# A change to a kernel

A Trainium2 kernel in Tile. Each change is traced through the code before it is run; then its result is given, and at the end why.

## The inputs

The reference program's inputs, by name, type and shape:

~~~text
x: float32 [8, 256, 1024]
ctx_4096: float32 [8, 256, 1024]
mask_BxSxS2_ff1: float32 [8, 256, 256]
g_xattn: float32 [2]
g_ffn: float32 [2]
L0_ffn_W: float32 [1024, 1024]
L0_ffn_b: float32 [1024]
L0_ffn_A: float32 [64, 1024]
L0_ffn_B: float32 [1024, 64]
L0_ffn_gate_w: float32 [4, 1024]
L0_ffn_gate_b: float32 [4]
L1_xattn_wq: float32 [1024, 4096]
L1_xattn_wk: float32 [1024, 1024]
L1_xattn_wv: float32 [1024, 1024]
L1_xattn_wo: float32 [4096, 1024]
L1_ffn_W_base: float32 [1024, 1024]
L1_ffn_b_base: float32 [1024]
L1_ffn_enc0: float32 [32, 1024]
L1_ffn_enc1: float32 [8, 1024]
L1_ffn_coefs0: float32 [3, 1024, 32]
L1_ffn_coefs1: float32 [3, 1024, 8]
L1_ffn_mask0: bool [3, 1024, 32]
L1_ffn_mask1: bool [3, 1024, 8]
~~~

## The kernel

This version passes the check below. Parts that the changes do not touch are left out, as marked.

~~~python
import math
from contextlib import ExitStack
import numpy as np
import concourse.bass as bass
import concourse.tile as tile
from concourse import mybir
from concourse._compat import with_exitstack
from concourse.masks import make_identity
F32 = mybir.dt.float32
U8 = mybir.dt.uint8
AF = mybir.ActivationFunctionType
ALU = mybir.AluOpType
AX = mybir.AxisListType
PSUM = bass.MemoryType.PSUM
P = 128
B, S, D = 8, 256, 1024
KC = D // P
NPASS = 2
BP = B // NPASS
TT = BP * S // P
HALF = 512
N_Q, N_KV = 32, 8
GROUP = N_Q // N_KV
DH = 128
# ... lines 25 to 30 stand in the diff
@with_exitstack
def flamingo_kernel(ctx: ExitStack, tc: tile.TileContext, a: dict, out: bass.AP):
    nc = tc.nc
# ... lines 34 to 39 stand in the diff
    nc.vector.memset(eps, EPS)
# ... lines 41 to 48 stand in the diff
    tg = const.tile([P, 2, 2], F32, name="tg")
    nc.scalar.activation(tg, gates, AF.Tanh)
    tg_x = [tg[:, i, 0:1] for i in range(2)]
# ... lines 52 to 65 stand in the diff
                nc.sync.dma_start(co[:, e], a["coefs"][e].rearrange("(c p) r -> p c r", p=P))
                nc.sync.dma_start(mk[:, e], a["cmask"][e].rearrange("(c p) r -> p c r", p=P))
            mf = fp.tile([P, 3, KC, R1], F32, name="mf")
            nc.vector.tensor_copy(mf, mk)
            nc.vector.tensor_mul(co, co, mf)
# ... lines 71 to 92 stand in the diff
        rstd = stats.tile([P, TT], F32, tag="rstd", name="rstd")
        for i, xt in enumerate(tiles):
            st = stats.tile([P, 2, 6], F32, tag="st", name="st")
            for h in range(2):
                nc.vector.bn_stats(st[:, h, :], xt[:, h * HALF : (h + 1) * HALF])
            nc.vector.bn_aggr(mv[:, i, :], st.rearrange("p a b -> p (a b)"))
        nc.scalar.activation(rstd[:, :n], mv[:, :n, 1], AF.Sqrt, bias=eps)
        nc.vector.reciprocal(rstd[:, :n], rstd[:, :n])
        return mv, rstd
    def normed(dst, xt, mv, rstd, i):
        nc.vector.tensor_scalar(
            dst, xt, mv[:, i, 0:1], rstd[:, i : i + 1], ALU.subtract, ALU.mult
        )
    def transposed(dst, src, psum, tag):
        for q in range(KC // 4):
            pt = psum.tile([P, 4, P], F32, tag=tag, name="pt")
            for k in range(4):
                c = q * 4 + k
                nc.tensor.transpose(pt[:, k, :], src[:, c * P : (c + 1) * P], ident)
# ... lines 112 to 268 stand in the diff
            tc.tile_pool(name="f0_t", bufs=2, space=PSUM) as ps_t,
            tc.tile_pool(name="f0_s", bufs=2, space=PSUM) as ps_s,
            tc.tile_pool(name="f0_o", bufs=4, space=PSUM) as ps_o,
        ):
            mv, rstd = norm_stats(xt)
            def prepare(t):
                xn = w2.tile([P, D], F32, tag="xn", name="xn")
                normed(xn, xt[t], mv, rstd, t)
                xnT = w2.tile([P, KC, P], F32, tag="xnT", name="xnT")
                transposed(xnT, xn, ps_t, "t")
                pa = ps_s.tile([P, R0 + NG], F32, tag="s", name="pa")
                for c in range(KC):
                    nc.tensor.matmul(
                        pa, xnT[:, c, :], ag[:, c, :], start=(c == 0), stop=(c == KC - 1)
                    )
                sc = w2.tile([P, NG], F32, tag="sc", name="sc")
                nc.vector.tensor_add(sc, pa[:, R0 : R0 + NG], gate_b)
                best = w2.tile([P, 1], F32, tag="best", name="best")
# ... lines 287 to 289 left out
                past = w2.tile([P, NG - 1], F32, tag="past", name="past")
                nc.vector.tensor_scalar(past, sc[:, 0 : NG - 1], best, None, ALU.is_lt)
                xa = w2.tile([P, R0 + 1], F32, tag="xa", name="xa")
                nc.vector.memset(xa[:, R0 : R0 + 1], 1.0)
                nc.vector.tensor_copy(xa[:, 0:8], pa[:, 0:8])
                for i in range(NG - 1):
                    r = slice(8 << i, 16 << i)
                    nc.vector.tensor_scalar(xa[:, r], pa[:, r], past[:, i : i + 1], None, ALU.mult)
                px = ps_s.tile([R0 + 1, P], F32, tag="s", name="px")
                nc.tensor.transpose(px, xa, ident)
                xaT = w2.tile([R0 + 1, P], F32, tag="xaT", name="xaT")
                nc.scalar.copy(xaT, px)
                return xnT, xaT
            def project(t, xnT, xaT):
                for h in range(2):
                    cols = slice(h * HALF, (h + 1) * HALF)
                    po = ps_o.tile([P, HALF], F32, tag="o", name="po")
                    for c in range(KC):
                        nc.tensor.matmul(
                            po, xnT[:, c, :], w0[c][:, cols], start=(c == 0), stop=False
                        )
                    nc.tensor.matmul(po, xaT, bl[:, cols], start=False, stop=True)
                    residual(xt[t][:, cols], po, tg_f[0])
            pending = None
            for t in range(TT):
                got = prepare(t)
                if pending is not None:
                    project(*pending)
                pending = (t, *got)
            project(*pending)
    def rope(dst, ps, cos, sin, pool):
        H = P // 2
        t0 = pool.tile([P, HALF], F32, tag="rope0", name="rope0", bufs=1)
        t1 = pool.tile([P, HALF], F32, tag="rope1", name="rope1", bufs=1)
        two = lambda t: t.rearrange("p (b s) -> p b s", b=2)
        tab = lambda t: t.unsqueeze(1).to_broadcast([t.shape[0], 2, S])
        nc.vector.tensor_mul(two(t0), two(ps), tab(cos))
# ... lines 327 to 366 stand in the diff
                tc.tile_pool(name="at_n", bufs=2) as w2,
                tc.tile_pool(name="at_nt", bufs=4, space=PSUM) as ps_t,
            ):
                mv, rstd = norm_stats(xt)
                for t in range(TT):
                    xn = w2.tile([P, D], F32, tag="xn", name="xn")
                    normed(xn, xt[t], mv, rstd, t)
                    transposed(xnT[:, t], xn, ps_t, "t")
            with (
                tc.tile_pool(name="at1", bufs=1) as w1,
                tc.tile_pool(name="at2", bufs=2) as w2,
                tc.tile_pool(name="at_mm", bufs=2, space=PSUM) as ps_mm,
                tc.tile_pool(name="at_sc", bufs=2, space=PSUM) as ps_sc,
                tc.tile_pool(name="at_wt", bufs=2, space=PSUM) as ps_wt,
                tc.tile_pool(name="at_av", bufs=2, space=PSUM) as ps_av,
            ):
                tab = w1.tile([P, 2, S], F32, name="tab")
                nc.sync.dma_start(tab, a["rope_q"])
                keep = []
                for b in range(BP):
                    mf = w2.tile([P, 2, S], F32, tag="s", name="mf", bufs=4)
                    nc.sync.dma_start(
                        mf, a["mask"][p * BP + b].rearrange("(i p) k -> p i k", p=P)
                    )
                    kb = w1.tile([P, 2, S], U8, name=f"keep{b}")
# ... lines 392 to 400 stand in the diff
                        wo[h] = w2.tile([P, D], F32, tag="wo", name="wo", bufs=GROUP)
                        nc.sync.dma_start(wo[h], a["wo"][h * DH : (h + 1) * DH, :])
                    ps = ps_mm.tile([P, HALF], F32, tag="mm", name="ps_q")
                    for c in range(KC):
                        nc.tensor.matmul(
                            ps,
                            wq[h][:, c, :],
                            xnT[:, n * 4 : (n + 1) * 4, c, :],
                            start=(c == 0),
                            stop=(c == KC - 1),
                        )
                    qT = w2.tile([P, HALF], F32, tag="qT", name="qT")
                    rope(qT, ps, tab[:, 0, :], tab[:, 1, :], w1)
                    return qT
                def scores(g, n, j, qT):
                    got = []
                    for bb in range(2):
                        b = n * 2 + bb
                        ps = ps_sc.tile([P, 2, S], F32, tag="sc", name="ps_s")
                        for i in range(2):
                            q0 = bb * S + i * P
# ... lines 422 to 428 stand in the diff
                        s = w2.tile([P, 2, S], F32, tag="s", name="s", bufs=4)
                        nc.gpsimd.memset(s, MASKED)
                        nc.vector.copy_predicated(s, keep[b], ps)
                        nmx = stats.tile([P, 2], F32, tag="nmx", name="nmx", bufs=4)
                        nc.vector.tensor_reduce(nmx, s, AX.X, ALU.max, negate=True)
                        tot = stats.tile([P, 2], F32, tag="tot", name="tot", bufs=4)
                        for i in range(2):
                            nc.scalar.activation(
                                s[:, i, :],
                                s[:, i, :],
                                AF.Exp,
                                bias=nmx[:, i : i + 1],
                                accum_out=tot[:, i : i + 1],
                            )
                        nc.vector.reciprocal(tot, tot)
                        for i in range(2):
                            nc.vector.tensor_scalar(
                                s[:, i, :], s[:, i, :], tot[:, i : i + 1], None, ALU.mult
                            )
                        got.append(s)
                    return got
                def values(g, n, j, got):
                    av = ps_av.tile([P, HALF], F32, tag="av", name="av")
                    for bb in range(2):
                        b = n * 2 + bb
                        pt = ps_wt.tile([P, 2, S], F32, tag="wt", name="pt")
                        for c in range(2):
                            for i in range(2):
                                nc.tensor.transpose(
                                    pt[:, c, i * P : (i + 1) * P],
                                    got[bb][:, i, c * P : (c + 1) * P],
                                    ident,
                                )
                        wT = w2.tile([P, 2, S], F32, tag="wT", name="wT")
                        nc.scalar.copy(wT, pt)
# ... lines 464 to 470 stand in the diff
                            )
                    oT = w2.tile([P, HALF], F32, tag="oT", name="oT", bufs=GROUP + 1)
                    nc.scalar.copy(oT, av)
                    return oT
                def project(g, n, oTs):
                    for t in range(4):
                        for h in range(2):
                            cols = slice(h * HALF, (h + 1) * HALF)
                            po = ps_mm.tile([P, HALF], F32, tag="mm", name="po")
                            for j in range(GROUP):
                                nc.tensor.matmul(
                                    po,
                                    oTs[j][:, t * P : (t + 1) * P],
                                    wo[g * GROUP + j][:, cols],
                                    start=(j == 0),
                                    stop=(j == GROUP - 1),
                                )
                            residual(xt[n * 4 + t][:, cols], po, tg_x[1])
                oTs = []
                def finish(item, got):
                    oTs.append(values(*item, got))
                    if len(oTs) == GROUP:
                        project(item[0], item[1], oTs)
# ... lines 494 to 496 left out
                for k, item in enumerate(items):
                    following = queries(*items[k + 1]) if k + 1 < len(items) else None
                    got = scores(*item, qT)
                    if before is not None:
                        finish(*before)
                    before = item, got
                    qT = following
                finish(*before)
    def fourier_ffn(p, xt):
# ... lines 506 to 521 stand in the diff
                xn = w2.tile([P, D], F32, tag="xn", name="xn")
# ... lines 523 to 546 stand in the diff
            pending = None
            for t in range(TT):
                got = prepare(t)
                if pending is not None:
                    project(*pending)
                pending = (t, *got)
            project(*pending)
    for p in range(NPASS):
        xt = []
        for t in range(TT):
            x = xpool.tile([P, D], F32, tag="x", name="x")
# ... lines 558 to 619 stand in the diff
    c["rope_q"] = tab / math.sqrt(DH)
    k = np.arange(1, D // 2)
    n = np.arange(D)
    th = 2 * np.pi * ((k[:, None] * n[None, :]) % D).astype(f64) / D
    four = np.empty((D, D), f64)
    four[0] = 1.0 / math.sqrt(D)
    four[1 : D - 1 : 2] = math.sqrt(2.0 / D) * np.cos(th)
    four[2:D:2] = math.sqrt(2.0 / D) * np.sin(th)
    four[D - 1] = np.where(n % 2 == 0, 1.0, -1.0) / math.sqrt(D)
    c["fourier"] = four
# ... lines 630 to 640 stand in the diff
        "w0": i["L0_ffn_W"].T,
        "ag": rows(np.concatenate([i["L0_ffn_A"], i["L0_ffn_gate_w"]], 0).T),
        "bl": np.concatenate([i["L0_ffn_B"].T, i["L0_ffn_b"][None, :]], 0),
        "gate_b": i["L0_ffn_gate_b"],
        "wq": i["L1_xattn_wq"].reshape(KC, P, N_Q, DH).transpose(2, 1, 0, 3),
        "wk": i["L1_xattn_wk"].reshape(KC, P, N_KV, DH).transpose(2, 1, 0, 3),
# ... lines 647 to 654 stand in the diff
def kernel(**inputs):
    import concourse.bacc as bacc
    from concourse.bass_utils import run_bass_kernel_spmd
    nc = bacc.Bacc("TRN2", target_bir_lowering=False, num_devices=1)
    given = _layout({n: np.asarray(v) for n, v in inputs.items()}) | _constants()
    arrays, args = {}, {}
    for name, v in given.items():
        v = np.ascontiguousarray(v)
# ... lines 663 to 666 left out
    out = nc.dram_tensor("out_dram", (B * S, D), F32, kind="ExternalOutput").ap()
# ... lines 668 to 670 left out
    return r.results[0]["out_dram"].reshape(B, S, D)
~~~

## The check

Each version is built for the chip and then run in the instruction-level simulator with its race detector on. The run must end, and the outputs must be finite and agree with the reference within bounds. A version can fail by a data race, a semaphore race, a deadlock, NaN or inf, wrong values, a read of memory that it has not written, or a refusal by the build. The simulator fills memory that was never written with NaN and refuses most reads of bytes that still belong to an earlier tile. Tile gives a tile its slot at its first write; tiles of one tag take their slots in the order in which the code first writes them, while other ready work may be reordered; a deadlock over slots is found when the kernel is built. The race detector takes semaphore waits and drains, with what follows from them, as order. Queue order serves between TensorE's matmuls and transposes, except in the row-tile case below; on another engine it does not order a compute instruction's write after an earlier compute instruction's read, whatever the distance. It also counts as data races, when nothing orders them, two engines on one PSUM bank and 32-partition quadrant, reads included; two matmuls from different row tiles of one tiling mode into one bank and quadrant; and two Pool instructions in which different Q7 cores both read or both write the same 16 partitions, the cores being counted from each operand's start partition. A wait on an engine's compute instruction covers its earlier compute instructions. Most reads of SBUF or PSUM bytes last written under another tensor's name are refused, padding included.

## Change 1, to the kernel above

~~~diff
--- before.py
+++ after.py
@@ -25,6 +25,7 @@
 R0 = 64
 NG = 4
 R1 = 40
+NB = 512
 EPS = 1e-5
 NEG = -3.0e38
 MASKED = -1.0e9
@@ -34,6 +35,7 @@
     const = ctx.enter_context(tc.tile_pool(name="const", bufs=1))
     xpool = ctx.enter_context(tc.tile_pool(name="x", bufs=TT))
     stats = ctx.enter_context(tc.tile_pool(name="stats", bufs=2))
+    dram = ctx.enter_context(tc.tile_pool(name="dram", bufs=1, space=bass.MemoryType.DRAM))
     ident = const.tile([P, P], F32, name="ident")
     make_identity(nc, ident)
     eps = const.tile([P, 1], F32, name="eps")
@@ -41,8 +43,6 @@
     pair = const.tile([P, 1], F32, name="pair")
     nc.vector.memset(pair, 1.0)
     nc.vector.memset(pair[0:1, :], 0.0)
-    npair = const.tile([P, 1], F32, name="npair")
-    nc.vector.tensor_scalar(npair, pair, -1.0, None, ALU.mult)
     gates = const.tile([P, 2, 2], F32, name="gates")
     nc.sync.dma_start(gates[:, :, 0], a["g_xattn"].partition_broadcast(P))
     nc.sync.dma_start(gates[:, :, 1], a["g_ffn"].partition_broadcast(P))
@@ -52,14 +52,18 @@
     tg_f = [tg[:, i, 1:2] for i in range(2)]
     gate_b = const.tile([P, NG], F32, name="gate_b")
     nc.sync.dma_start(gate_b, a["gate_b"].partition_broadcast(P))
-    dec = const.tile([R1 + 1, D], F32, name="dec")
-    def fold_decoder():
+    bias1 = const.tile([P, D], F32, name="bias1")
+    nc.sync.dma_start(bias1, a["b1"].partition_broadcast(P))
+    nc.vector.tensor_scalar(bias1, bias1, tg_f[1], None, ALU.mult)
+    kT_d = dram.tile([N_KV, P, B * S], F32, name="kT_d")
+    v_d = dram.tile([B * S, N_KV * DH], F32, name="v_d")
+    w1_d = dram.tile([D, D], F32, name="w1_d")
+    def fold_last_layer():
         with (
             tc.tile_pool(name="fold1", bufs=1) as fp,
-            tc.tile_pool(name="fold", bufs=3) as fp3,
-            tc.tile_pool(name="fold_ps", bufs=1, space=PSUM) as fps,
+            tc.tile_pool(name="fold", bufs=2) as fp2,
+            tc.tile_pool(name="fold_ps", bufs=2, space=PSUM) as fps,
         ):
-            nc.sync.dma_start(dec[R1 : R1 + 1, :], a["b1"])
             co = fp.tile([P, 3, KC, R1], F32, name="co")
             mk = fp.tile([P, 3, KC, R1], U8, name="mk")
             for e in range(3):
@@ -71,22 +75,30 @@
             ws = fp.tile([P, KC, R1], F32, name="ws")
             nc.vector.tensor_add(ws, co[:, 0], co[:, 1])
             nc.vector.tensor_add(ws, ws, co[:, 2])
-            acc = [fps.tile([R1, HALF], F32, name=f"acc{h}") for h in range(2)]
+            encr = fp.tile([R1, D], F32, name="encr")
+            nc.sync.dma_start(encr, a["encr"])
+            dec = fp.tile([R1, D], F32, name="dec")
+            for h in range(2):
+                cols = slice(h * HALF, (h + 1) * HALF)
+                acc = fps.tile([P, HALF], F32, tag="fold", name="acc")
+                for c in range(KC):
+                    ft = fp2.tile([P, HALF], F32, tag="ft", name="ft")
+                    nc.sync.dma_start(ft, a["fourier"][c * P : (c + 1) * P, cols])
+                    nc.tensor.matmul(
+                        acc[0:R1, :], ws[:, c, :], ft, start=(c == 0), stop=(c == KC - 1)
+                    )
+                nc.scalar.activation(dec[:, cols], acc[0:R1, :], AF.Copy, scale=0.5)
             for c in range(KC):
-                ft = fp3.tile([P, D], F32, name="ft")
-                nc.sync.dma_start(ft, a["fourier"][c * P : (c + 1) * P, :])
+                wt = fp2.tile([P, D], F32, tag="wt", name="w1in")
+                nc.sync.dma_start(wt, a["w1"][c * P : (c + 1) * P, :])
                 for h in range(2):
+                    cols = slice(h * HALF, (h + 1) * HALF)
+                    acc = fps.tile([P, HALF], F32, tag="fold", name="acc")
                     nc.tensor.matmul(
-                        acc[h],
-                        ws[:, c, :],
-                        ft[:, h * HALF : (h + 1) * HALF],
-                        start=(c == 0),
-                        stop=(c == KC - 1),
+                        acc, encr[:, c * P : (c + 1) * P], dec[:, cols], start=True, stop=True
                     )
-            for h in range(2):
-                nc.scalar.activation(
-                    dec[0:R1, h * HALF : (h + 1) * HALF], acc[h], AF.Copy, scale=0.5
-                )
+                    nc.vector.tensor_add(wt[:, cols], wt[:, cols], acc)
+                nc.sync.dma_start(w1_d[c * P : (c + 1) * P, :], wt)
     def norm_stats(tiles):
         n = len(tiles)
         mv = stats.tile([P, TT, 2], F32, tag="mv", name="mv")
@@ -112,157 +124,133 @@
             nc.scalar.copy(dst[:, q * 4 : q * 4 + 4, :], pt)
     def residual(xs, ps, g):
         nc.vector.scalar_tensor_tensor(xs, ps, g, xs, ALU.mult, ALU.add)
-    def autocorrelation(p, xt):
-        with (
-            tc.tile_pool(name="ac1", bufs=1) as c1,
-            tc.tile_pool(name="ac2", bufs=2) as w2,
-            tc.tile_pool(name="acw", bufs=8) as w8,
-            tc.tile_pool(name="ac_dft", bufs=4, space=PSUM) as ps_dft,
-            tc.tile_pool(name="ac_cor", bufs=2, space=PSUM) as ps_cor,
-            tc.tile_pool(name="ac_out", bufs=2, space=PSUM) as ps_out,
-        ):
-            fwd = c1.tile([P, 2, 2 * P], F32, name="fwd")
-            nc.sync.dma_start(fwd, a["dft_fwd"])
-            inv = c1.tile([P, 2, S], F32, name="inv")
-            nc.sync.dma_start(inv, a["dft_inv"])
-            wodd = c1.tile([P, 2, 2 * P], F32, name="wodd")
-            nc.sync.dma_start(wodd, a["odd_w"])
-            vodd = c1.tile([P, 2, 2 * P], F32, name="vodd")
-            nc.sync.dma_start(vodd, a["odd_v"])
-            inv2 = c1.tile([P, 4, S], F32, name="inv2")
-            nc.sync.dma_start(inv2, a["lag_inv"])
-            mv, rstd = norm_stats(xt)
-            batch = {}
-            def dft(mat, src, cols):
-                res = []
-                for part in range(2):
-                    ps = ps_dft.tile([P, HALF], F32, tag="dft", name="dft")
-                    for s in range(2):
-                        nc.tensor.matmul(
-                            ps,
-                            mat[:, s, part * P : (part + 1) * P],
-                            src[:, s, cols],
-                            start=(s == 0),
-                            stop=(s == 1),
-                        )
-                    res.append(ps)
-                return res
-            def sb(tag):
-                return w2.tile([P, HALF], F32, tag=tag, name=tag)
-            def correlate(b, h):
-                cols = slice(h * HALF, (h + 1) * HALF)
-                if h == 0:
-                    cn = w2.tile([P, 2, D], F32, tag="cn", name="cn")
-                    r0 = (p * BP + b) * S
-                    nc.sync.dma_start(
-                        cn, a["ctx"][r0 : r0 + S, :].rearrange("(s p) d -> p s d", p=P)
+    def autocorrelation(p, xt, pools):
+        c1, w1, w2, ps_dft, ps_cor, ps_out = pools
+        mats = c1.tile([P, 4, P], F32, name="mats")
+        nc.sync.dma_start(mats, a["dft"])
+        inv = c1.tile([P, 2, S], F32, name="inv")
+        nc.sync.dma_start(inv, a["dft_inv"])
+        inv2 = c1.tile([P, 4, S], F32, name="inv2")
+        nc.sync.dma_start(inv2, a["lag_inv"])
+        CE, SE, CO, SO = (mats[:, i, :] for i in range(4))
+        xs = list(xt)
+        for b in range(BP):
+            xr = w1.tile([P, D], F32, tag="xr", name="xr", bufs=BP)
+            r0 = (p * BP + b) * P
+            nc.sync.dma_start(xr, a["xr"][r0 : r0 + P, :])
+            xs[b * 2 + 1] = xr
+        mv, rstd = norm_stats(xs)
+        def dft(mat, src):
+            ps = ps_dft.tile([P, HALF], F32, tag="dft", name="dft")
+            nc.tensor.matmul(ps, mat, src, start=True, stop=True)
+            return ps
+        def sb(tag):
+            return w2.tile([P, HALF], F32, tag=tag, name=tag)
+        def products(r_ps, i_ps, r, i, rn, re, im, flip):
+            m0, m1 = w1.tile([P, HALF], F32, tag="m0", name="m0"), sb("m1")
+            m2, m3 = w1.tile([P, HALF], F32, tag="m2", name="m2"), sb("m3")
+            nc.vector.tensor_mul(m0, r_ps, r)
+            nc.vector.tensor_mul(m1, r_ps, i)
+            nc.vector.tensor_mul(m2, i_ps, i)
+            nc.vector.tensor_mul(m3, i_ps, rn)
+            nc.gpsimd.tensor_add(re, m0, m2)
+            if flip:
+                nc.gpsimd.tensor_sub(im, m1, m3)
+            else:
+                nc.gpsimd.tensor_sub(im, m3, m1)
+        def correlate(b, h):
+            cols = slice(h * HALF, (h + 1) * HALF)
+            r0 = (p * BP + b) * S
+            cn = w2.tile([P, 2, HALF], F32, tag="cn", name="cn")
+            nc.sync.dma_start(
+                cn, a["ctx"][r0 : r0 + S, cols].rearrange("(s p) d -> p s d", p=P)
+            )
+            end = w2.tile([P, HALF], F32, tag="end", name="end")
+            nc.sync.dma_start(end, a["ctx"][r0 + P, cols].partition_broadcast(P))
+            xn = w1.tile([P, 2, HALF], F32, tag="xn", name="xn")
+            for s in range(2):
+                normed(xn[:, s, :], xs[b * 2 + s][:, cols], mv, rstd, b * 2 + s)
+            qe, qo, ke, ko = sb("qe"), sb("qo"), sb("ke"), sb("ko")
+            nc.gpsimd.tensor_add(ke, cn[:, 0, :], cn[:, 1, :])
+            nc.gpsimd.tensor_sub(ko, cn[:, 0, :], cn[:, 1, :])
+            nc.gpsimd.tensor_add(qe, xn[:, 0, :], xn[:, 1, :])
+            nc.gpsimd.tensor_sub(qo, xn[:, 0, :], xn[:, 1, :])
+            nc.vector.scalar_tensor_tensor(ke, end, -2.0, ke, ALU.mult, ALU.add)
+            kr_ps, ki_ps = dft(CE, ke), dft(SE, ko)
+            kr, ki, kn = sb("kr"), sb("ki"), sb("kn")
+            nc.scalar.copy(kr, kr_ps)
+            nc.scalar.copy(kn, kr_ps)
+            nc.scalar.activation(ki, ki_ps, AF.Copy, scale=pair)
+            nc.scalar.copy(kn[0:1, :], ki_ps[0:1, :])
+            qr_ps, qi_ps = dft(CE, qe), dft(SE, qo)
+            re, im = sb("re"), sb("im")
+            products(qr_ps, qi_ps, kr, ki, kn, re, im, False)
+            vr_ps, vi_ps = dft(CO, ko), dft(SO, ke)
+            vr, vi = sb("vr"), sb("vi")
+            nc.scalar.copy(vr, vr_ps)
+            nc.scalar.copy(vi, vi_ps)
+            nc.vector.scalar_tensor_tensor(
+                kr[0:1, :], end[0:1, :], 2.0 * S, kr[0:1, :], ALU.mult, ALU.add
+            )
+            w = w2.tile([P, 4, S], F32, tag="w", name="w")
+            for c in range(4):
+                ch = slice(c * P, (c + 1) * P)
+                cor = ps_cor.tile([P, S], F32, tag="cor", name="cor")
+                nc.tensor.matmul(cor, re[:, ch], inv[:, 0, :], start=True, stop=False)
+                nc.tensor.matmul(cor, im[:, ch], inv[:, 1, :], start=False, stop=True)
+                top = w2.tile([P, 16], F32, tag="top", name="top", bufs=4)
+                left = w2.tile([P, S], F32, tag="left", name="left")
+                took = w2.tile([P, S], F32, tag="took", name="took")
+                nc.vector.max(top[:, 0:8], cor)
+                nc.vector.match_replace(left, top[:, 0:8], cor, NEG)
+                nc.vector.max(top[:, 8:16], left)
+                nc.vector.memset(top[:, 11:16], NEG)
+                nc.vector.match_replace(took, top[:, 8:16], left, NEG)
+                neg = w2.tile([P, 1], F32, tag="neg", name="neg", bufs=4)
+                nc.vector.tensor_scalar(neg, top[:, 0:1], -1.0, None, ALU.mult)
+                ex = w2.tile([P, S], F32, tag="ex", name="ex")
+                nc.scalar.activation(ex, cor, AF.Exp, bias=neg)
+                tot = w2.tile([P, 1], F32, tag="tot", name="tot", bufs=4)
+                nc.vector.scalar_tensor_tensor(
+                    w[:, c, :], took, NEG, ex, ALU.is_equal, ALU.mult, accum_out=tot
+                )
+                nc.vector.reciprocal(tot, tot)
+                nc.scalar.activation(w[:, c, :], w[:, c, :], AF.Copy, scale=tot)
+            we = w1.tile([P, 4, P], F32, tag="we", name="we")
+            wo = w1.tile([P, 4, P], F32, tag="wo", name="wo")
+            nc.gpsimd.tensor_add(we, w[:, :, 0:P], w[:, :, P:S])
+            nc.gpsimd.tensor_sub(wo, w[:, :, 0:P], w[:, :, P:S])
+            return kr, ki, kn, vr, vi, we, wo
+        def aggregate(b, h, kr, ki, kn, vr, vi, we, wo):
+            cols = slice(h * HALF, (h + 1) * HALF)
+            wt = []
+            for t, src in enumerate((we, wo)):
+                pt = ps_out.tile([P, HALF], F32, tag="out", name="pt")
+                for c in range(4):
+                    nc.tensor.transpose(pt[:, c * P : (c + 1) * P], src[:, c, :], ident)
+                wt.append(w1.tile([P, HALF], F32, tag=f"wt{t}", name=f"wt{t}"))
+                nc.scalar.copy(wt[t], pt)
+            wr_ps, wi_ps = dft(CE, wt[0]), dft(SE, wt[1])
+            er, ei = sb("re"), sb("im")
+            products(wr_ps, wi_ps, kr, ki, kn, er, ei, True)
+            wr_ps, wi_ps = dft(CO, wt[1]), dft(SO, wt[0])
+            odr, odi = sb("odr"), sb("odi")
+            products(wr_ps, wi_ps, vr, vi, vr, odr, odi, True)
+            for l in range(2):
+                po = ps_out.tile([P, HALF], F32, tag="out", name="po")
+                for k, sp in enumerate((er, ei, odr, odi)):
+                    nc.tensor.matmul(
+                        po, inv2[:, k, l * P : (l + 1) * P], sp, start=(k == 0), stop=(k == 3)
                     )
-                    last = w2.tile([1, D], F32, tag="last", name="last")
-                    nc.sync.dma_start(last, a["ctx"][r0 + S - 1 : r0 + S, :])
-                    xn = w2.tile([P, 2, D], F32, tag="xn", name="xn")
-                    for s in range(2):
-                        normed(xn[:, s, :], xt[b * 2 + s], mv, rstd, b * 2 + s)
-                    batch[b] = cn, last, xn
-                cn, last, xn = batch[b]
-                kr_ps, ki_ps = dft(fwd, cn, cols)
-                kr, ki, kn = sb("kr"), sb("ki"), sb("kn")
-                nc.scalar.copy(ki, ki_ps)
-                nc.scalar.copy(kr, kr_ps)
-                nc.scalar.copy(kn, kr_ps)
-                nc.vector.tensor_copy(kn[0:1, :], ki[0:1, :])
-                qr_ps, qi_ps = dft(fwd, xn, cols)
-                m0, m1, m2, m3 = sb("m0"), sb("m1"), sb("m2"), sb("m3")
-                re, im = sb("re"), sb("im")
-                nc.vector.tensor_mul(m0, qr_ps, kr)
-                nc.vector.tensor_mul(m1, qr_ps, ki)
-                nc.vector.tensor_mul(m2, qi_ps, ki)
-                nc.vector.tensor_mul(m3, qi_ps, kn)
-                nc.vector.scalar_tensor_tensor(re, m2, pair, m0, ALU.mult, ALU.add)
-                nc.vector.scalar_tensor_tensor(im, m1, npair, m3, ALU.mult, ALU.add)
-                vr_ps, vi_ps = dft(vodd, cn, cols)
-                vr, vi = sb("vr"), sb("vi")
-                nc.scalar.copy(vr, vr_ps)
-                nc.scalar.copy(vi, vi_ps)
-                nc.vector.scalar_tensor_tensor(
-                    kr[0:1, :], last[:, cols], float(S), kr[0:1, :], ALU.mult, ALU.add
-                )
-                weights = []
-                for c in range(4):
-                    ch = slice(c * P, (c + 1) * P)
-                    cor = ps_cor.tile([P, S], F32, tag="cor", name="cor")
-                    nc.tensor.matmul(cor, re[:, ch], inv[:, 0, :], start=True, stop=False)
-                    nc.tensor.matmul(cor, im[:, ch], inv[:, 1, :], start=False, stop=True)
-                    top = w8.tile([P, 16], F32, tag="top", name="top")
-                    left = w2.tile([P, S], F32, tag="left", name="left")
-                    took = w2.tile([P, S], F32, tag="took", name="took")
-                    nc.vector.max(top[:, 0:8], cor)
-                    nc.vector.match_replace(left, top[:, 0:8], cor, NEG)
-                    nc.vector.max(top[:, 8:16], left)
-                    nc.vector.memset(top[:, 11:16], NEG)
-                    nc.vector.match_replace(took, top[:, 8:16], left, NEG)
-                    neg = w8.tile([P, 1], F32, tag="neg", name="neg")
-                    nc.vector.tensor_scalar(neg, top[:, 0:1], -1.0, None, ALU.mult)
-                    ex = w2.tile([P, S], F32, tag="ex", name="ex")
-                    nc.scalar.activation(ex, cor, AF.Exp, bias=neg)
-                    w = w8.tile([P, S], F32, tag="w", name="w")
-                    tot = w8.tile([P, 1], F32, tag="tot", name="tot")
-                    nc.vector.scalar_tensor_tensor(
-                        w, took, NEG, ex, ALU.is_equal, ALU.mult, accum_out=tot
-                    )
-                    nc.vector.reciprocal(tot, tot)
-                    nc.scalar.activation(w, w, AF.Copy, scale=tot)
-                    weights.append(w)
-                return kr, ki, kn, vr, vi, weights
-            def aggregate(b, h, kr, ki, kn, vr, vi, weights):
-                cols = slice(h * HALF, (h + 1) * HALF)
-                wt = w2.tile([P, 2, HALF], F32, tag="wt", name="wt")
-                for t in range(2):
-                    pt = ps_out.tile([P, HALF], F32, tag="out", name="pt")
-                    for c in range(4):
-                        nc.tensor.transpose(
-                            pt[:, c * P : (c + 1) * P],
-                            weights[c][:, t * P : (t + 1) * P],
-                            ident,
-                        )
-                    nc.scalar.copy(wt[:, t, :], pt)
-                every = slice(0, HALF)
-                wr_ps, wi_ps = dft(fwd, wt, every)
-                m0, m1, m2, m3 = sb("m0"), sb("m1"), sb("m2"), sb("m3")
-                er, ei = sb("re"), sb("im")
-                nc.vector.tensor_mul(m0, wr_ps, kr)
-                nc.vector.tensor_mul(m1, wr_ps, ki)
-                nc.vector.tensor_mul(m2, wi_ps, ki)
-                nc.vector.tensor_mul(m3, wi_ps, kn)
-                nc.vector.scalar_tensor_tensor(er, m2, pair, m0, ALU.mult, ALU.add)
-                nc.vector.scalar_tensor_tensor(ei, m1, npair, m3, ALU.mult, ALU.add)
-                wr_ps, wi_ps = dft(wodd, wt, every)
-                m0, m1, m2, m3 = sb("m0"), sb("m1"), sb("m2"), sb("m3")
-                odr, odi = sb("odr"), sb("odi")
-                nc.vector.tensor_mul(m0, wr_ps, vr)
-                nc.vector.tensor_mul(m1, wr_ps, vi)
-                nc.vector.tensor_mul(m2, wi_ps, vi)
-                nc.vector.tensor_mul(m3, wi_ps, vr)
-                nc.gpsimd.tensor_add(odr, m2, m0)
-                nc.gpsimd.tensor_sub(odi, m1, m3)
-                for l in range(2):
-                    po = ps_out.tile([P, HALF], F32, tag="out", name="po")
-                    for k, sp in enumerate((er, ei, odr, odi)):
-                        nc.tensor.matmul(
-                            po,
-                            inv2[:, k, l * P : (l + 1) * P],
-                            sp,
-                            start=(k == 0),
-                            stop=(k == 3),
-                        )
-                    residual(xt[b * 2 + l][:, cols], po, tg_x[0])
-            pending = None
-            for b in range(BP):
-                for h in range(2):
-                    got = correlate(b, h)
-                    if pending is not None:
-                        aggregate(*pending)
-                    pending = (b, h, *got)
-            aggregate(*pending)
+                residual(xt[b * 2 + l][:, cols], po, tg_x[0])
+        pending = None
+        for b in range(BP):
+            for h in range(2):
+                got = correlate(b, h)
+                if pending is not None:
+                    aggregate(*pending)
+                pending = (b, h, *got)
+        aggregate(*pending)
     def lora_ffn(xt, w0, ag, bl):
         with (
             tc.tile_pool(name="f0", bufs=2) as w2,
@@ -327,40 +315,45 @@
         nc.vector.tensor_mul(two(t1[0:H, :]), two(ps[H:P, :]), tab(sin[H:P, :]))
         nc.vector.tensor_mul(two(t1[H:P, :]), two(ps[0:H, :]), tab(sin[0:H, :]))
         nc.gpsimd.tensor_add(dst, t0, t1)
-    def keys_values(p, kT, v, ctxT):
-        with (
-            tc.tile_pool(name="kv1", bufs=1) as w1,
-            tc.tile_pool(name="kv2", bufs=2) as w2,
-            tc.tile_pool(name="kv_ps", bufs=4, space=PSUM) as ps_kv,
-        ):
-            tab = w1.tile([P, 2, S], F32, name="tab")
-            nc.sync.dma_start(tab, a["rope_k"])
-            for g in range(N_KV):
-                wk = w2.tile([P, KC, DH], F32, tag="wk", name="wk")
-                nc.sync.dma_start(wk, a["wk"][g])
-                for n in range(2):
-                    cols = slice(n * HALF, (n + 1) * HALF)
-                    ps = ps_kv.tile([P, HALF], F32, tag="kv", name="ps_k")
-                    for c in range(KC):
-                        nc.tensor.matmul(
-                            ps, wk[:, c, :], ctxT[c][:, cols], start=(c == 0), stop=(c == KC - 1)
-                        )
-                    rope(kT[:, g, cols], ps, tab[:, 0, :], tab[:, 1, :], w1)
-            for h in range(2):
-                wv = w1.tile([P, KC, HALF], F32, tag="wv", name="wv", bufs=2)
-                nc.sync.dma_start(wv, a["wv"][h])
-                for t in range(TT):
-                    ps = ps_kv.tile([P, HALF], F32, tag="kv", name="ps_v")
-                    for c in range(KC):
-                        nc.tensor.matmul(
-                            ps,
-                            ctxT[c][:, t * P : (t + 1) * P],
-                            wv[:, c, :],
-                            start=(c == 0),
-                            stop=(c == KC - 1),
-                        )
-                    nc.scalar.copy(v[:, t, h * HALF : (h + 1) * HALF], ps)
-    def attention(p, xt, kT, v):
+    def keys_values(n, pools):
+        w1, w2, ps_kv = pools
+        t0 = n * NB
+        tab = w1.tile([P, 2, S], F32, tag="tab", name="tab")
+        nc.sync.dma_start(tab, a["rope_k"])
+        ctxT = []
+        for c in range(KC):
+            cx = w1.tile([P, NB], F32, tag=f"ctxT{c}", name=f"ctxT{c}")
+            nc.sync.dma_start(cx, a["ctxT"][c * P : (c + 1) * P, t0 : t0 + NB])
+            ctxT.append(cx)
+        for g in range(N_KV):
+            wk = w2.tile([P, KC, DH], F32, tag="wk", name="wk")
+            nc.sync.dma_start(wk, a["wk"][g])
+            ps = ps_kv.tile([P, NB], F32, tag="kv", name="ps_k")
+            for c in range(KC):
+                nc.tensor.matmul(ps, wk[:, c, :], ctxT[c], start=(c == 0), stop=(c == KC - 1))
+            kT = w2.tile([P, NB], F32, tag="kv", name="kT")
+            rope(kT, ps, tab[:, 0, :], tab[:, 1, :], w1)
+            nc.sync.dma_start(kT_d[g, :, t0 : t0 + NB], kT)
+        for h in range(2):
+            wv = []
+            for c in range(KC):
+                wv.append(w1.tile([P, HALF], F32, tag=f"wv{c}", name=f"wv{c}"))
+                nc.sync.dma_start(wv[c], a["wv"][h, :, c, :])
+            for t in range(NB // P):
+                ps = ps_kv.tile([P, HALF], F32, tag="kv", name="ps_v")
+                for c in range(KC):
+                    nc.tensor.matmul(
+                        ps,
+                        ctxT[c][:, t * P : (t + 1) * P],
+                        wv[c],
+                        start=(c == 0),
+                        stop=(c == KC - 1),
+                    )
+                v = w2.tile([P, HALF], F32, tag="kv", name="v")
+                nc.scalar.copy(v, ps)
+                r0 = t0 + t * P
+                nc.sync.dma_start(v_d[r0 : r0 + P, h * HALF : (h + 1) * HALF], v)
+    def attention(p, xt):
         with tc.tile_pool(name="at_x", bufs=1) as xp:
             xnT = xp.tile([P, TT, KC, P], F32, name="xnT")
             with (
@@ -392,9 +385,20 @@
                     nc.vector.tensor_scalar(kb, mf, 0.0, None, ALU.not_equal)
                     keep.append(kb)
                 items = [(g, n, j) for g in range(N_KV) for n in range(2) for j in range(GROUP)]
-                wq, wo = {}, {}
+                wq, wo, kT, v = {}, {}, {}, {}
+                r0 = p * BP * S
                 def queries(g, n, j):
                     h = g * GROUP + j
+                    if n == 0 and j == 0:
+                        kT[g] = w2.tile([P, BP * S], F32, tag="kT", name="kT")
+                        nc.sync.dma_start(kT[g], kT_d[g, :, r0 : r0 + BP * S])
+                        v[g] = w2.tile([P, TT, DH], F32, tag="v", name="v")
+                        nc.sync.dma_start(
+                            v[g],
+                            v_d[r0 : r0 + BP * S, g * DH : (g + 1) * DH].rearrange(
+                                "(t p) d -> p t d", p=P
+                            ),
+                        )
                     if n == 0:
                         wq[h] = w2.tile([P, KC, DH], F32, tag="wq", name="wq", bufs=5)
                         nc.sync.dma_start(wq[h], a["wq"][h])
@@ -422,7 +426,7 @@
                             nc.tensor.matmul(
                                 ps[:, i, :],
                                 qT[:, q0 : q0 + P],
-                                kT[:, g, b * S : (b + 1) * S],
+                                kT[g][:, b * S : (b + 1) * S],
                                 start=True,
                                 stop=True,
                             )
@@ -464,7 +468,7 @@
                         for c in range(2):
                             nc.tensor.matmul(
                                 av[:, bb * S : (bb + 1) * S],
-                                v[:, b * 2 + c, g * DH : (g + 1) * DH],
+                                v[g][:, b * 2 + c, :],
                                 wT[:, c, :],
                                 start=(c == 0),
                                 stop=(c == 1),
@@ -506,16 +510,13 @@
         with (
             tc.tile_pool(name="f1c", bufs=1) as w1,
             tc.tile_pool(name="f1", bufs=2) as w2,
-            tc.tile_pool(name="f1_t", bufs=2, space=PSUM) as ps_t,
-            tc.tile_pool(name="f1_s", bufs=2, space=PSUM) as ps_s,
+            tc.tile_pool(name="f1_t", bufs=4, space=PSUM) as ps_t,
             tc.tile_pool(name="f1_o", bufs=4, space=PSUM) as ps_o,
         ):
-            enc = w1.tile([P, KC, R1], F32, name="enc")
-            nc.sync.dma_start(enc, a["enc"])
             w = []
             for c in range(KC):
                 wc = w1.tile([P, D], F32, name=f"w1_{c}")
-                nc.sync.dma_start(wc, a["w1"][c * P : (c + 1) * P, :])
+                nc.sync.dma_start(wc, w1_d[c * P : (c + 1) * P, :])
                 w.append(wc)
             mv, rstd = norm_stats(xt)
             def prepare(t):
@@ -523,24 +524,16 @@
                 normed(xn, xt[t], mv, rstd, t)
                 xnT = w2.tile([P, KC, P], F32, tag="xnT", name="xnT")
                 transposed(xnT, xn, ps_t, "t")
-                pe = ps_s.tile([R1, P], F32, tag="s", name="pe")
-                for c in range(KC):
-                    nc.tensor.matmul(
-                        pe, enc[:, c, :], xnT[:, c, :], start=(c == 0), stop=(c == KC - 1)
-                    )
-                eT = w2.tile([R1 + 1, P], F32, tag="eT", name="eT")
-                nc.vector.memset(eT, 1.0)
-                nc.scalar.copy(eT[0:R1, :], pe)
-                return xnT, eT
-            def project(t, xnT, eT):
+                nc.gpsimd.tensor_add(xt[t], xt[t], bias1)
+                return (xnT,)
+            def project(t, xnT):
                 for h in range(2):
                     cols = slice(h * HALF, (h + 1) * HALF)
                     po = ps_o.tile([P, HALF], F32, tag="o", name="po")
                     for c in range(KC):
                         nc.tensor.matmul(
-                            po, xnT[:, c, :], w[c][:, cols], start=(c == 0), stop=False
+                            po, xnT[:, c, :], w[c][:, cols], start=(c == 0), stop=(c == KC - 1)
                         )
-                    nc.tensor.matmul(po, eT, dec[:, cols], start=False, stop=True)
                     residual(xt[t][:, cols], po, tg_f[1])
                 r0 = (p * TT + t) * P
                 nc.sync.dma_start(out[r0 : r0 + P, :], xt[t])
@@ -558,62 +551,65 @@
             r0 = (p * TT + t) * P
             nc.sync.dma_start(x, a["x"][r0 : r0 + P, :])
             xt.append(x)
+        with (
+            tc.tile_pool(name="ac1", bufs=1) as c1,
+            tc.tile_pool(name="acw", bufs=1) as aw1,
+            tc.tile_pool(name="ac2", bufs=2) as aw2,
+            tc.tile_pool(name="ac_dft", bufs=3, space=PSUM) as ps_dft,
+            tc.tile_pool(name="ac_cor", bufs=1, space=PSUM) as ps_cor,
+            tc.tile_pool(name="ac_out", bufs=2, space=PSUM) as ps_out,
+            tc.tile_pool(name="kv1", bufs=1) as kw1,
+            tc.tile_pool(name="kv2", bufs=2) as kw2,
+            tc.tile_pool(name="kv_ps", bufs=2, space=PSUM) as ps_kv,
+        ):
+            autocorrelation(p, xt, (c1, aw1, aw2, ps_dft, ps_cor, ps_out))
+            for n in range(p * BP * S // NB, (p + 1) * BP * S // NB):
+                keys_values(n, (kw1, kw2, ps_kv))
         if p == 0:
-            fold_decoder()
+            fold_last_layer()
         with tc.tile_pool(name="f0w", bufs=1, side="right") as fw:
             w0 = [fw.tile([P, D], F32, name=f"w0_{c}") for c in range(KC)]
             ag = fw.tile([P, KC, R0 + NG], F32, name="ag")
             bl = fw.tile([R0 + 1, D], F32, name="bl")
-            autocorrelation(p, xt)
             for c in range(KC):
                 nc.sync.dma_start(w0[c], a["w0"][c * P : (c + 1) * P, :])
             nc.sync.dma_start(ag, a["ag"])
             nc.sync.dma_start(bl, a["bl"])
             lora_ffn(xt, w0, ag, bl)
-        with tc.tile_pool(name="kv", bufs=1) as kv:
-            kT = kv.tile([P, N_KV, BP * S], F32, name="kT")
-            v = kv.tile([P, TT, N_KV * DH], F32, name="v")
-            with tc.tile_pool(name="ctxT", bufs=1) as cp:
-                ctxT = []
-                for c in range(KC):
-                    cx = cp.tile([P, BP * S], F32, name=f"ctxT{c}")
-                    nc.sync.dma_start(
-                        cx, a["ctxT"][c * P : (c + 1) * P, p * BP * S : (p + 1) * BP * S]
-                    )
-                    ctxT.append(cx)
-                keys_values(p, kT, v, ctxT)
-            attention(p, xt, kT, v)
+        attention(p, xt)
         fourier_ffn(p, xt)
 def _constants():
     f64 = np.float64
     c = {}
-    t = np.arange(S)
+    n = np.arange(P)
     f = np.arange(P)
-    ang = 2 * np.pi * ((t[:, None] * f[None, :]) % S).astype(f64) / S
-    cos, sin = np.cos(ang), np.sin(ang)
+    fs = np.where(f == 0, P, f)
+    turn = lambda k, m: 2 * np.pi * ((k * m) % (8 * S)).astype(f64) / (8 * S)
+    half = 2 * n[:, None] + 1
+    c["dft"] = np.stack(
+        [
+            np.cos(turn(half, 4 * f)),
+            np.sin(turn(half, 4 * fs)),
+            np.cos(turn(half, 2 * (2 * f + 1))),
+            np.sin(turn(half, 2 * (2 * f + 1))),
+        ],
+        1,
+    )
+    t = np.concatenate([n, S - 1 - n])
+    even_c = np.cos(turn(8 * f[:, None], t))
+    even_s = np.sin(turn(8 * f[:, None], t))
     nyq = np.where(t % 2 == 0, 1.0, -1.0)
-    sin_n = sin.copy()
-    sin_n[:, 0] = nyq
-    chunks = lambda m: m.reshape(2, P, 2 * P).transpose(1, 0, 2)
-    c["dft_fwd"] = chunks(np.concatenate([cos, sin_n], 1))
     w = np.where(f == 0, 1.0, 2.0)[:, None] / S
-    inv_i = 2.0 / S * sin.T
+    inv_i = 2.0 / S * even_s
     inv_i[0] = nyq / S
-    c["dft_inv"] = np.stack([w * cos.T, inv_i], 1)
-    n = np.arange(2 * S)
-    ango = 2 * np.pi * ((n[:, None] * (2 * f + 1)[None, :]) % (2 * S)).astype(f64) / (2 * S)
-    full = np.concatenate([np.cos(ango), np.sin(ango)], 1)
-    c["odd_w"] = chunks(full[:S])
-    vals = full[:S].copy()
-    vals[S - 1] += full[S:].sum(0)
-    c["odd_v"] = chunks(vals)
-    even_r = w / 2 * cos.T
-    even_i = -sin.T / S
-    even_i[0] = nyq / (2 * S)
-    odd_r, odd_i = np.cos(ango[:S]).T / S, np.sin(ango[:S]).T / S
-    c["lag_inv"] = np.stack([even_r, even_i, odd_r, odd_i], 1)
+    c["dft_inv"] = np.stack([w * even_c, inv_i], 1)
+    even_i = even_s / S
+    even_i[0] = -nyq / (2 * S)
+    odd = turn(4 * (2 * f[:, None] + 1), t)
+    lag_inv = np.stack([w / 2 * even_c, even_i, np.cos(odd) / S, np.sin(odd) / S], 1)
+    c["lag_inv"] = np.concatenate([lag_inv[:, :, :P], lag_inv[:, :, : P - 1 : -1]], 2)
     inv_freq = 1.0 / 10000.0 ** (np.arange(0, DH, 2, dtype=np.float32) / np.float32(DH))
-    rot = (t.astype(np.float32)[:, None] * inv_freq.astype(np.float32)[None, :]).astype(f64)
+    rot = (np.arange(S).astype(np.float32)[:, None] * inv_freq.astype(np.float32)[None, :]).astype(f64)
     rc, rs = np.cos(rot).T, np.sin(rot).T
     tab = np.stack([np.concatenate([rc, rc]), np.concatenate([rs, -rs])], 1)
     c["rope_k"] = tab
@@ -630,11 +626,12 @@
     return {name: np.ascontiguousarray(m, dtype=np.float32) for name, m in c.items()}
 def _layout(i):
     rows = lambda m: m.reshape(KC, P, -1).transpose(1, 0, 2)
-    ctx = i["ctx_4096"].reshape(B * S, D)
+    turned = lambda m: np.concatenate([m[:, :P], m[:, : P - 1 : -1]], 1)
     return {
         "x": i["x"].reshape(B * S, D),
-        "ctx": ctx,
-        "ctxT": ctx.T,
+        "xr": i["x"][:, : P - 1 : -1].reshape(B * P, D),
+        "ctx": turned(i["ctx_4096"]).reshape(B * S, D),
+        "ctxT": i["ctx_4096"].reshape(B * S, D).T,
         "mask": i["mask_BxSxS2_ff1"],
         "g_xattn": i["g_xattn"],
         "g_ffn": i["g_ffn"],
@@ -647,8 +644,8 @@
         "wv": i["L1_xattn_wv"].reshape(KC, P, 2, HALF).transpose(2, 1, 0, 3),
         "wo": i["L1_xattn_wo"],
         "w1": i["L1_ffn_W_base"].T,
-        "b1": i["L1_ffn_b_base"][None, :],
-        "enc": rows(np.concatenate([i["L1_ffn_enc0"], i["L1_ffn_enc1"]], 0).T),
+        "b1": i["L1_ffn_b_base"],
+        "encr": np.concatenate([i["L1_ffn_enc0"], i["L1_ffn_enc1"]], 0),
         "coefs": np.concatenate([i["L1_ffn_coefs0"], i["L1_ffn_coefs1"]], 2),
         "cmask": np.concatenate([i["L1_ffn_mask0"], i["L1_ffn_mask1"]], 2),
     }
~~~

### Trace

**Step 1. The hunks in order.**
- Constant `NB = 512`, and a DRAM pool `dram`.
- `npair` goes.
- `dec` leaves `const`; `bias1` ([P, D]) enters, with DRAM tiles `kT_d`, `v_d`, `w1_d`.
- `fold_last_layer` forms w1 + encᵀ·dec into `w1_d`, with PSUM tag "fold", 2 banks.
- `autocorrelation` is rewritten with folded DFTs; its pools come from the caller, with `w1` single-buffered and `w2` double-buffered.
- `keys_values` works on 512-token blocks and writes to DRAM.
- `attention` reloads `kT[g]` and `v[g]`.
- `fourier_ffn` drops the encoder and adds `bias1` on Pool.
- The pass loop opens nine pools together for autocorrelation and keys/values.
- `_constants` and `_layout` change to match.

**Step 2. Does the even transform keep the values?** `half * 4f / (8S)` is (2n+1)f/(2S), a half-sample shift. For the partner t = 255−n the angle becomes 2πf−θ, so cosine takes the sum and sine the difference: `dft(CE, qe)`, `dft(SE, qo)`. Row f = 0 of the sine uses `fs` = 128, giving (−1)^n, the Nyquist term. The shift cancels in q·conj(k). `ki` has row 0 zeroed through `scale=pair`, which replaces the `pair` and `npair` factors.

**Step 3. What of `-2.0` and `2.0 * S`?** `end` is row `r0 + P` of the turned context, original row 255. Adding −2·end to the 128 folded sums subtracts `end` from every value, so only f = 0 changes. That moves every lag's correlation by one constant, which top-k and softmax ignore. Later `kr[0]` is Σv − S·end and needs Σv + S·end, so 2S·end is right. It is written after `products` has read `kr`. The odd bins of a constant over 2S are zero, so `vodd`'s correction is not needed.

**Step 4. Signs and order of the inverse.** With `flip` True, ei = m1 − m3, the opposite of the old ei; `even_i` changes sign too, its Nyquist row included. Odd terms keep m1 − m3 and +sin. `lag_inv`'s second half is reversed from t = 255..128 to 128..255, so `residual` meets natural rows, while `xr` serves only as input. The arithmetic agrees.

**Step 5. Can single-buffered `we` and `wo` lock the slots?** `correlate(k+1)` writes `we` before `aggregate(k)` reads the older one in code order. The older slot frees after `nc.tensor.transpose(pt[...], src[:, c, :], ident)`. Those transposes need older `we`/`wo`, `ident` and an "out" bank. Earlier PE work, the `cor` matmuls, does not depend on the new `we`, so Pool waits and PE proceeds. Tags m0–m3, re and im are written in `correlate` ahead of `we`, with readers that need nothing from it. No cycle appears.

**Step 6. PSUM.** 3 + 1 + 2 + 2 = 8 banks in the joint block; each tile is at most 2 KiB. The fold uses 2 banks, the last layer 4 + 4. All fit.

**Step 7. Does the joint block fit SBUF?** Nine pools are open at once, six of them in SBUF, over `const`, `x` and `stats`. Bytes per partition:
- `x`: 8 × 4096 = 32768.
- `ac1`: `mats` 2048, `inv` 2048, `inv2` 4096: 8192.
- `acw`: `xr` 4 × 4096 = 16384; m0, m2 4096; `xn` 4096; `we`, `wo` 4096; wt0, wt1 4096: 32768.
- `ac2`, per buffer: fifteen [P, 512] tags (qe, qo, ke, ko, kr, ki, kn, re, im, vr, vi, odr, odi, m1, m3) 30720; `cn` 4096; `end` 2048; `w` 4096; left, took, ex 3072: 44032. Doubled: 88064. `top` adds 4 × 64 = 256; `neg` and `tot` add at least 32.
- `kv1`: `tab` 2048; eight `ctxT` 16384; eight `wv` 16384; rope0 and rope1 4096: 38912.
- `kv2`: (4096 for `wk` + 2048 for "kv") × 2 = 12288.

The pools without `const`, `stats` and small tiles make 32768 + 8192 + 32768 + 88064 + 38912 + 12288 = 212992. `const` adds `bias1` 4096, `ident` 512 and about 56 more: 4664. The small `ac2` tiles add 288 or more and `stats` a few hundred. The sum is about 218,300 bytes, roughly 213 KiB.

The Trainium skill's SBUF page gives 224 KiB active per partition on trn2, about 208 KiB (212,992 bytes) after the 16 KiB descriptor scratch. The large tags alone reach that number, and `const` goes some 5 KiB past it.

**Step 8. Is that limit consistent with the kernel before the change?** Old attention: `x` 32768, kT and v 65536, `xnT` 32768, `at1` 8192 and `at2` 63488, plus `const` and `stats` of about 5–6 KB: about 208,000 bytes, under 212,992. Old autocorrelation: right-side weights 39040, `x` 32768, 12288, 108544 and about 9 KB, plus `const`: also about 207,000. Both fit. The two new users never overlapped before; now the single `with` holds `acw`, `ac2`, `kv1` and `kv2` until both calls return, so no pool can take another's bytes.

**Step 9. Can a tag have been counted twice?** `rope` passes `bufs=1` and `w1` is `kw1`, counted once. `kT` and `v` share "kv", counted once. `er`/`ei` reuse "re"/"im", counted once. `bufs=BP` is 4. The f0w weights, opened later, are not in the sum. The total stands.

**Step 10. Remaining places.** Folding: `encr` slices [40, 128] against `dec` [40, 512] give [128, 512], added to w1 rows; `dec` is written in both halves before use. `bias1` is scaled by `tg_f[1]` after `tg` is computed. Pool's add to `xt[t]` follows `normed`'s read and precedes `residual`, under Tile's dependencies. `kT_d` and `v_d` columns and rows for the pass are written before attention loads them: blocks 0, 1, then 2, 3. Attention itself shrinks by 48 KiB. Operands start at partition 0, Pool touches no PSUM, and each VectorE instruction has at most one PSUM input.

**Step 11. Weighing.** The folded mathematics, slots, PSUM and DRAM handoffs close. The one fault found is space: the joint autocorrelation and keys/values block asks for about 213 KiB where about 208 KiB is usable. It is independent of schedule and met at build. The forecast is a refusal for lack of SBUF space; the remaining doubt is whether the builder's limit is exactly that figure.

Verdict before the run: the build refuses it (chance of passing: 13 in 100).

### Result

The version was refused by the build.

~~~text
ValueError: Not enough space for pool "kv2" with 12 kb per partition, max_allocated=0 in MemoryType.SB. There was 6.125 kb per partition left
  Pool allocated at kernel.py:562
  line 666, in kernel: flamingo_kernel(tc, args, out)
~~~

## Trying a fix

Step 7 already found this fault: the joint block's total passes the usable space. The message places it at `kv2`, whose 12 kb meets 6.125 kb left, so 5.875 kb is missing. Single-buffering `cn` and `end` frees 4096 + 2048 bytes, 6 kb, and keeps both calls' pools open together.

~~~diff
--- before.py
+++ after.py
@@ -162,9 +162,9 @@
             cols = slice(h * HALF, (h + 1) * HALF)
             r0 = (p * BP + b) * S
-            cn = w2.tile([P, 2, HALF], F32, tag="cn", name="cn")
+            cn = w2.tile([P, 2, HALF], F32, tag="cn", name="cn", bufs=1)
             nc.sync.dma_start(
                 cn, a["ctx"][r0 : r0 + S, cols].rearrange("(s p) d -> p s d", p=P)
             )
-            end = w2.tile([P, HALF], F32, tag="end", name="end")
+            end = w2.tile([P, HALF], F32, tag="end", name="end", bufs=1)
             nc.sync.dma_start(end, a["ctx"][r0 + P, cols].partition_broadcast(P))
             xn = w1.tile([P, 2, HALF], F32, tag="xn", name="xn")
~~~

The space before `kv2` grows from 6.125 to 12.125 kb, which leaves 128 bytes after its 12 kb. Each new `cn` or `end` waits only for readers inside the preceding `correlate`, none of which needs the new tile, so no slot cycle arises. Later blocks hold fewer bytes and PSUM stays at eight banks. The doubt is a second fault in the rewritten code that the early refusal hid. Chance of passing: 82 in 100.

The patched version passed the check.

The run confirms that the pools fit and that no second fault hid behind the refusal, though the patched version was not run on a chip. The patch cures the fault and keeps the joint block. It gives up one overlap: the loads of the next `cn` and `end` now wait for the last readers of the current ones. The printed code shows no other place to mend.

## Why change 1 failed

Pools opened in one `with` hold their bytes together until it closes, so their tag bytes times `bufs`, with those of every pool around them, have to stay within the usable part of SBUF. The Trainium skill's SBUF page gives that as 224 KiB less 16 KiB of scratch, about 208 KiB per partition. Before the change, `autocorrelation` and `keys_values` opened their pools in separate blocks, so the second could reuse the bytes of the first.

On a chip. The build refuses this version, so no program exists and nothing reaches a chip.

The trace in hindsight. The forecast was right. Step 7 decided it, and its byte sums recount: the large tags come to 212992, exactly 208 KiB.

Step 7 is false in "six of them in SBUF": five are (`ac1`, `acw`, `ac2`, `kv1`, `kv2`), the other four being PSUM. Its "some 5 KiB past it" is 4664 bytes for `const` alone and about 5304 with the small tiles, against a shortfall of 5.875 kb, 6016 bytes; the rest is likely padding of small tiles.

Step 10 is false in "Operands start at partition 0": `rope` reads `ps[H:P, :]`, which starts at 64.

The message prints no total, so it does not settle exactly the doubt about the builder's limit; with these sums the limit comes within 1 KiB of 208 KiB. The patched version shows that the single-buffered `we` and `wo` do not lock.

To carry over. When a change opens the pools of two formerly separate phases in one `with`, add tag bytes times `bufs` over all pools open at once, `const` and `stats` included, and compare with about 208 KiB per partition.
